# A change to a kernel

A Trainium2 kernel in raw Bass. Each change is traced through the code before it is run; then its result is given, and at the end why.

## The inputs

From the reference program:

~~~python
kernel_name = 'mk_macaron_d1_jaxref_r8_05fe4f'
~~~

The reference program's inputs, by name, type and shape:

~~~text
L0_attn_x: float32 [8, 512, 128]
L0_attn_Wq: float32 [128, 128]
L0_attn_Wk: float32 [128, 64]
L0_attn_Wv: float32 [128, 64]
L0_attn_Wo: float32 [128, 128]
L0_attn_head_scales: float32 [8]
L0_attn_head_dirs: float32 [8, 3]
L0_ffn_gate_w: float32 [16, 128]
L0_ffn_w1: float32 [16, 128, 512]
L0_ffn_w2: float32 [16, 512, 128]
~~~

## The kernel

This version passes the check below. Parts that the changes do not touch are left out, as marked.

~~~python
from contextlib import ExitStack
import numpy as np
import concourse.bass as bass
from concourse import mybir
F32 = mybir.dt.float32
BF16 = mybir.dt.bfloat16
I32 = mybir.dt.int32
ALU = mybir.AluOpType
ACT = mybir.ActivationFunctionType
X = mybir.AxisListType.X
P = 128
B, T, D = 8, 512, 128
TOKENS = B * T
TILES = TOKENS // P
TB = T // P
H, KV, HD = 8, 4, 16
G = H // KV
SINKS = 4
E, FF = 16, 512
CAP = 320
PAIRS = E // 2
HALF = P // 2
PC = 2 * CAP // P
FC = FF // P
ROW = D + 4
MEAN, RSTD, WEIGHT, TOKEN = D, D + 1, D + 2, D + 3
NOWHERE = 8000.0
EPS = 1e-5
SCALE = 0.25
MASKED = -1e30
PITCH = 32
KR = HD + 1
QBUF = 3
SG = 32
SR = G * SG
PAYS = 4
# ... lines 37 to 40 left out
    def add(name, a):
        a = np.ascontiguousarray(a, np.float32).reshape(P, -1)
        tabs[name] = a
        cols[name] = a.shape[1]
# ... lines 45 to 61 left out
    def addh(name, a):
        tabs16[name] = np.ascontiguousarray(a, np.float32).reshape(P, -1)
        cols16[name] = tabs16[name].shape[1]
# ... lines 65 to 83 left out
    def __init__(self, sem):
        self.sem, self.base, self.local, self.turn = sem, 0, 0, None
    def enter(self, turn, per):
        self.base, self.local, self.turn, self.per = self.value(), 0, turn, per
    def leave(self, turns):
        assert self.local == self.per, (self.sem, self.local, self.per)
        self.base, self.local, self.turn = self.base + turns * self.per, 0, None
    def value(self):
        at = self.base + self.local
        return at if self.turn is None else self.turn * self.per + at
    def up(self):
        self.local += 1
        return self.value()
class Bank:
    def __init__(self):
        self.last = None
    def take(self, eng, i, sem, reads, wait=lambda eng, s, value: eng.wait_ge(s, value)):
        if self.last is not None:
            s, value, at = self.last
            v = value(at if isinstance(at, int) == isinstance(i, int) else i - 1)
            if not isinstance(v, int) or v > 0:
                wait(eng, s, v)
        self.last = (sem, reads, i)
    def drain(self, eng, i):
        s, value, at = self.last
        eng.wait_ge(s, value(at if isinstance(at, int) else i - 1))
def macaron(nc, x, Wq, Wk, Wv, Wo, head_scales, head_dirs, gate_w, w1, w2, out):
    cf, at, ch, ath = constants()
# ... lines 112 to 114 left out
    slots_d = [nc.dram_tensor(f"slots{i}", (E * CAP, ROW), F32, kind="Internal").ap() for i in range(2)]
    x1_d = nc.dram_tensor("x1", (TOKENS, D), F32, kind="Internal").ap()
# ... lines 117 to 124 left out
    with ctx:
        def sb(name, shape, dt=F32):
            return ctx.enter_context(nc.sbuf_tensor(name, shape, dt))
        def sem(name):
            return ctx.enter_context(nc.semaphore(name))
        cft = sb("cft", [P, cf.shape[1]])
        cht = sb("cht", [P, ch.shape[1]], BF16)
        tab = {k: cft[:, a:b] for k, (a, b) in at.items()}
        tab16 = {k: cht[:, a:b] for k, (a, b) in ath.items()}
        ident, identb = tab["ident"], tab16["identb"]
        cos4 = tab["cos"].rearrange("p (t d) -> p t d", t=TB)
        sin4 = tab["sin"].rearrange("p (t d) -> p t d", t=TB)
# ... lines 137 to 209 left out
        sc = [ctx.enter_context(nc.psum_tensor(f"sc{i}", [P, 2, 512], F32)) for i in range(2)]
        b4, b5, b6, b7 = (ctx.enter_context(nc.psum_tensor(f"b{i}", [P, 512], F32)) for i in (4, 5, 6, 7))
        hid = [sc[0][:, 0, 0:CAP], sc[0][:, 1, 0:CAP], sc[1][:, 0, 0:CAP], sc[1][:, 1, 0:CAP]]
        yps = [b6[:, 0:CAP], b7[:, 0:CAP]]
        tables_in = sem("tables_in")
# ... lines 215 to 258 left out
        a_turned = sem("a_turned")
        a_xnT = sem("a_xnT")
        a_qkv = sem("a_qkv")
        a_qkv_copied = sem("a_qkv_copied")
        a_roped = sem("a_roped")
        a_bent = sem("a_bent")
        a_first = sem("a_first")
        a_sinks = sem("a_sinks")
        q_cleared = sem("q_cleared")
        a_vs = sem("a_vs")
        a_vsink = sem("a_vsink")
        qk_turned = sem("qk_turned")
        qk_copied = sem("qk_copied")
        v_copied = sem("v_copied")
        s_ready = sem("s_ready")
        s_maxed = sem("s_maxed")
        sink_ready = sem("sink_ready")
        nm_ready = sem("nm_ready")
        nm_turned = sem("nm_turned")
        nm_copied = sem("nm_copied")
        sinks_cleared = sem("sinks_cleared")
        ps_diff = sem("ps_diff")
        ps_exp = sem("ps_exp")
        ps_turned = sem("ps_turned")
        ps_copied = sem("ps_copied")
        st_ready = sem("st_ready")
        st_exp = sem("st_exp")
        pv_ready = sem("pv_ready")
        u_copied = sem("u_copied")
        u_turned = sem("u_turned")
        o_normed = sem("o_normed")
        o_turned = sem("o_turned")
        o_copied = sem("o_copied")
        wo_ready = sem("wo_ready")
        x_added = sem("x_added")
        N_WEIGHTS = 8
        ST = TB - 1
        def wait(eng, s, value):
            if not isinstance(value, int) or value > 0:
                eng.wait_ge(s, value)
        def wait_apart(eng, s, value):
            if isinstance(value, int):
                return wait(eng, s, value)
            value = eng.to_reg(value)
            eng.wait_ge(tables_in, 48)
            eng.wait_ge(s, value)
        def has(i, n):
            return not isinstance(i, int) or 0 <= i < n
        def sweep(eng, step, start, lo, hi, stop, counts=()):
            for i in range(start, lo):
                step(i)
            with eng.Fori(lo, hi) as i:
                for c, per in counts:
                    c.enter(i - lo, per)
                step(i)
            for c, per in counts:
                c.leave(hi - lo)
            for i in range(hi, stop):
                step(i)
        def sweep2(eng, step, start, lo, hi, stop, counts=()):
            for i in range(start, lo):
                step(i, i // 2, i % 2)
            with eng.Fori(lo // 2, hi // 2) as j:
                for c, per in counts:
                    c.enter(j - lo // 2, per)
                for u in range(2):
                    step(j * 2 + u, j, u)
            for c, per in counts:
                c.leave((hi - lo) // 2)
            for i in range(hi, stop):
                step(i, i // 2, i % 2)
        E_LO, E_HI = 1, PAIRS - 1
        E2_LO, E2_HI = 2, PAIRS - 2
        HALVES = (range(0, TB // 2), range(TB // 2, TB))
        LAST = 2 * B - 1
        def scattered_of(b):
            return scattered[b % PAYS], 16 * TB * ((B + b) // PAYS)
        def tiles(n, k):
            return xall[:, bass.ds(n, k), :]
        def rotate(v, link, bb, u, done):
            half, h = HD // 2, H + KV
            two = slice(2 * u, 2 * u + 2)
            roped = qk[bb % QBUF][:, two, :, 0:HD]
            v.tensor_tensor(roped, qkv[:, two], cos4[:, two].unsqueeze(2).to_broadcast([P, 2, h, HD]), ALU.mult)
            v.tensor_tensor(rtmp[:, two, :, 0:half], qkv[:, two, :, half:], sin4[:, two, 0:half].unsqueeze(2).to_broadcast([P, 2, h, half]), ALU.mult)
            link(v.tensor_tensor(rtmp[:, two, :, half:], qkv[:, two, :, 0:half], sin4[:, two, half:].unsqueeze(2).to_broadcast([P, 2, h, half]), ALU.mult))
            v.tensor_tensor(roped, roped, rtmp[:, two], ALU.add).then_inc(done, 1)
        block = ctx.enter_context(nc.Block())
        @block.sync
        def _(sp):
            def load(b):
                wait(sp, x_in[b % 2], 16 * (b // 2))
                sp.dma_start(xall[:, TB * b:TB * (b + 1), :], x_b[b]).then_inc(x_in[b % 2], 16)
            load(0)
            sp.dma_start(cft[:, :], cf_d).then_inc(tables_in, 16)
            sp.dma_start(gw[:, :], gate_w).then_inc(tables_in, 16)
            sp.dma_start(cht[:, :], ch_d).then_inc(tables_in, 16)
            load(1)
            load(2)
            sp.wait_ge(fresh_made, 2)
            for a in range(PAIRS):
                sp.dma_start(slots_p[0][a], fresh[:]).then_inc(fresh_out[0], 16)
            for b in range(3, B):
                load(b)
            for i in range(2):
                sp.dma_start(w1s[i][:, :], w1[i]).then_inc(w1_in[i], 16)
                sp.dma_start(w2s[i][:], w2_e[i]).then_inc(w2_in[i], 16)
            for g in range(G):
                sp.dma_start(wqkv[:, KV * HD * g:KV * HD * (g + 1)].rearrange("p (j d) -> p j d", d=HD),
                             Wq.rearrange("c (j g d) -> c g j d", g=G, d=HD)[:, g]).then_inc(weights_in, 16)
            sp.dma_start(wqkv[:, D:D + KV * HD], Wk).then_inc(weights_in, 16)
            sp.dma_start(wqkv[:, D + KV * HD:2 * D], Wv).then_inc(weights_in, 16)
            sp.dma_start(wo[:, :], Wo).then_inc(weights_in, 16)
            for g in range(G):
                heads = slice(KV * g, KV * (g + 1))
                sp.dma_start(dirs[:, heads, :], head_dirs[g:H:G, :].unsqueeze(0).to_broadcast([P, KV, 3])).then_inc(weights_in, 16)
            sp.dma_start(hs_in[:, :], head_scales.unsqueeze(0).to_broadcast([P, H])).then_inc(weights_in, 16)
            sp.dma_start(x1_d, x_rows).then_inc(x_copied, 16)
            def experts(phase):
# ... lines 378 to 382 left out
                def step(p):
# ... lines 384 to 391 left out
                    if last_pair and phase == 1:
                        return
                    nxt = 0 if last_pair else p * 2 + 2
                    sp.wait_ge(e_hid, (g * 2 + 1) * FC)
                    sp.dma_start(w1s[0][:, :], w1[bass.ds(nxt, 1)].rearrange("e p f -> (e p) f")).then_inc(w1_in[0], 16)
# ... lines 397 to 420 left out
        def _(pe):
            mm, turn = nc.tensor.matmul, nc.tensor.transpose
            bank4, bank5, bank6, bank7 = Bank(), Bank(), Bank(), Bank()
            def warm(n, into=sc[1][:, 1, :]):
                for _ in range(n):
                    mm(into, identb, cht[:, 0:512], start=True, stop=True)
            pe.wait_ge(tables_in, 48)
            bank6.take(pe, 0, gw_copied, lambda i: 1)
            turn(b6[:, 0:E], gw[:, :], ident[0:E, 0:E]).then_inc(gw_turned, 1)
            def r_turn(g, i, g_of, bank, ps, normed, ts=range(TB)):
                bank.take(pe, i, r_xnT, lambda i: g_of(i) + 1)
                for t in ts:
                    pe.wait_ge(r_xn, normed + (t + 1))
                    last = turn(ps[:, P * t:P * (t + 1)], xn[:, t, :], ident)
                last.then_inc(r_turned, 1)
            def r_logit(g, i, g_of, bank, ps, ts=range(TB)):
                pe.wait_ge(r_xnT, g + 1)
                bank.take(pe, i, r_diff, lambda i: g_of(i) + 1)
                for t in ts:
                    last = mm(ps[:, E * t:E * (t + 1)], xnT[:, t, :], gwT[:, :], start=(t == ts[0]), stop=(t == ts[-1]), skip_group_check=True)
                last.then_inc(r_logits, 1)
            def r_ranks(g, i, g_of, bank, ps, ts=range(TB)):
                n = len(ts)
                pe.wait_ge(r_onehot, g + 1)
                bank.take(pe, i, r_based, lambda i: g_of(i) + 1)
                mm(ps[:, 0:n * E], tab16["upto"], onehot[:, ts[0]:ts[0] + n].rearrange("p t e -> p (t e)"), start=True, stop=False, skip_group_check=True)
                for t in range(n):
                    last = mm(ps[:, E * (t + 1):E * (n + 1)].rearrange("p (t e) -> p t e", e=E), tab16["ones"],
                              onehot[:, ts[0] + t:ts[0] + t + 1, :].to_broadcast([P, n - t, E]), start=False, stop=(t == n - 1), skip_group_check=True)
                last.then_inc(r_rank, 1)
            def route_step(k):
                if has(k + 1, B):
                    r_turn(k + 1, k, lambda i: i + 1, bank4, b4, (k + 1) * TB)
                if has(k, B):
                    r_ranks(k, k, lambda i: i, bank7, b7)
                if has(k + 1, B):
                    r_logit(k + 1, k, lambda i: i + 1, bank5, b5)
            for k in range(-1, B):
                route_step(k)
            def experts(phase):
                g0 = PAIRS * phase
                def turn_in(p):
                    g = p + g0
                    wait(pe, e_rows, (max(g - 2, g0) if isinstance(p, int) else g - 2) * PC)
                    for c in range(PC):
                        pe.wait_ge(e_xn, g * PC + (c + 1))
                        last = turn(b4[:, P * c:P * (c + 1)] if c < 4 else b5[:, 0:P], en[:, c, :], ident)
                    last.then_inc(e_turned, 1)
                def up(p, a):
                    g = p + g0
                    pe.wait_ge(w1_in[a], (g + 1) * 16)
                    if a == 0:
                        pe.wait_ge(e_xT, g + 1)
                    for f in range(FC):
                        wait(pe, e_gelu, (g * 2 + a - 1) * FC + f + 1)
                        mm(hid[f], w1s[a][:, P * f:P * (f + 1)], enT[:, :, HALF * a:HALF * (a + 1)],
                           start=True, stop=True).then_inc(e_hid, 1)
                def down(p, a):
                    g = p + g0
                    pe.wait_ge(w2_in[a], (g + 1) * 16)
                    wait(pe, e_yT[a], g)
                    for f in range(FC):
                        pe.wait_ge(e_gelu, (g * 2 + a) * FC + f + 1)
                        last = mm(yps[a], w2s[a][:, f, :], hT[a][:, f, :], start=(f == 0), stop=(f == FC - 1))
                    last.then_inc(e_yps[a], 1)
                def turn_back(p):
                    g = p + g0
                    for a in range(2):
                        pe.wait_ge(e_yT[a], g + 1)
                    if has(p + 2, PAIRS):
                        pe.wait_ge(e_xT, g + 3)
                    else:
                        pe.wait_ge(e_rows, g * PC)
                    for c in range(PC):
                        last = turn(b4[:, P * c:P * (c + 1)] if c < 4 else b5[:, 0:P], yT[:, c, :], ident)
                    last.then_inc(e_back, 1)
                def step(p):
# ... lines 498 to 529 left out
            def a_turn(bb, b):
                bank6.take(pe, bb, a_xnT, lambda bb: bb + 1)
                for t in range(TB):
                    pe.wait_ge(a_xn, bb * TB + (t + 1))
                    last = turn(b6[:, P * t:P * (t + 1)], an[:, t, :], ident)
                last.then_inc(a_turned, 1)
            def a_project(bb, b, half):
                pe.wait_ge(a_xnT, bb + 1)
                bank, ps = (bank7, b7) if bb == 0 and half else (bank6, b6)
                bank.take(pe, bb, a_qkv_copied, lambda bb: bb * 2 + half + 1)
                for u in range(2):
                    last = mm(ps[:, 2 * D * u:2 * D * (u + 1)], anT[:, 2 * half + u, :], wqkv[:, :],
                              start=(u == 0), stop=(u == 1), skip_group_check=True)
                last.then_inc(a_qkv, 1)
            def turn_sinks(n, t, bb):
                bank4.take(pe, n, ps_copied, lambda n: bb * ST + t)
                pe.wait_ge(ps_exp, bb * ST + t)
                turn(b4[0:SR, (G + 1) * P:(G + 2) * P], psk[t % 2][:].rearrange("p g r -> p (g r)"), ident).then_inc(ps_turned, 1)
            def turn_qk(n, t, bb, alone):
                pe.wait_ge(a_bent, bb + 2 if bb else t // 2 + 1)
                if alone:
                    bank4.take(pe, n, qk_copied, lambda n: n + 1)
                for i in range(G + 1):
                    last = turn(b4[:, P * i:P * (i + 1)], qk[bb % QBUF][:, t, KV * i:KV * (i + 1), :].rearrange("p j w -> p (j w)"), ident)
                last.then_inc(qk_turned, 1)
            def masks(n, t, h, more):
                if more:
                    pe.wait_ge(s_maxed, (n + 1) * 2 + h + 1)
                lo = 0 if t else 1
                for jj in range(2):
                    bank = sc[h][:, jj, :].rearrange("p (b g q) -> p b g q", b=2, g=G)
                    mm(bank[:, lo:], identb, tab16["turned_window"].rearrange("p (b q) -> p b q", b=2)[:, lo:].unsqueeze(2).to_broadcast([P, 2 - lo, G, P]),
                       start=True, stop=False, skip_group_check=True)
            def scores_wait(n, h):
                pe.wait_ge(qk_copied, n + 1)
                wait(pe, st_exp, n * 2 + h - 3)
                if n == 1 and h == 0:
                    pe.wait_ge(s_maxed, 1)
            def score(t, j, g):
                lo = 0 if t else P
                at = slice(PITCH * j, PITCH * j + HD)
                bank = sc[j // 2][:, j % 2, :].rearrange("p (g k) -> p g k", g=G)
                return mm(bank[:, g, lo:2 * P], qkT[at, t, g, :], qkT[at, t - 1:t + 1, G, :] if t else qkT[at, t, G, :],
                          start=(g == 0), stop=(g == G - 1), skip_group_check=True)
            def turned_score(n, t, j, kb):
                at = slice(PITCH * j, PITCH * j + KR)
                bank = sc[j // 2][:, j % 2, :].rearrange("p (b g q) -> p b g q", b=2, g=G)
                return mm(bank[:, kb], qkT[at, t - 1 + kb, G, :], qmT[n % 2][at, :, :], start=False, stop=(kb == 1), skip_group_check=True)
            def cross(n, t, h, m, u):
                if has(n, TILES):
                    scores_wait(n, h)
                if has(m, TILES):
                    pe.wait_ge(nm_copied, m + 1)
                for i in range(2):
                    for jj in range(2):
                        if has(n, TILES):
                            last_s = score(t, 2 * h + jj, i)
                        if has(m, TILES) and (u or i):
                            last_t = turned_score(m, u, 2 * (1 - h) + jj, i)
                if has(n, TILES):
                    last_s.then_inc(s_ready, 1)
                if has(m, TILES):
                    last_t.then_inc(st_ready, 1)
            def sink_scores(t, b):
                b0 = b
                bank7.take(pe, b, ps_diff, lambda b: b * ST + t)
                cols = b7[:, 0:H * SINKS].rearrange("p (h s) -> p h s", s=SINKS)
                if t == 1:
                    mm(cols, identb, tab16["sink1"].unsqueeze(1).to_broadcast([P, H, SINKS]), start=True, stop=False, skip_group_check=True)
                pe.wait_ge(a_sinks, b0 + 1)
                for g in range(G):
                    last = mm(cols[:, KV * g:KV * (g + 1)], qkT[:, t, g, :], kd[b0 % 2][:, :, :], start=(t > 1 and g == 0), stop=(g == G - 1), skip_group_check=True)
                last.then_inc(sink_ready, 1)
            def turn_max(n):
                pe.wait_ge(nm_ready, n + 1)
                bank6.take(pe, n, nm_copied, lambda n: n + 1)
                for g in range(G):
                    last = turn(b6[:, P * g:P * (g + 1)], qk[n // TB % QBUF][:, n % TB, KV * g:KV * (g + 1), :].rearrange("p j w -> p (j w)"), ident)
                last.then_inc(nm_turned, 1)
            def sink_values(b):
                bank7.take(pe, b, a_vsink, lambda b: b + 1, wait_apart)
                pe.wait_ge(v_copied, b * TB + 1)
                mm(b7[0:SR, 0:P], tab["repeat"][0:SINKS, :],
                   vaug[0:SINKS, 0].rearrange("p j c -> p (j c)"), start=True, stop=True).then_inc(a_vs, 1)
            def values(n, t):
                pe.wait_ge(v_copied, n + 1)
                wait(pe, u_copied, n)
                wait(pe, o_normed, n)
                pe.wait_ge(st_exp, n * 2 + 2)
                first = 0 if t else 1
                for kb in range(first, 2):
                    for j in range(KV):
                        last = mm(b5[2 * HD * j:2 * HD * (j + 1), 0:G * P], vaug[:, t - 1 + kb, j, :],
                                  probs[t % 2][:, j, kb].rearrange("p g q -> p (g q)"),
                                  start=(kb == first), stop=(t == 0 and kb == 1), skip_group_check=True)
                if not t:
                    last.then_inc(pv_ready, 1)
            def sink_product(t, bb):
                pe.wait_ge(ps_copied, bb * ST + t)
                pe.wait_ge(a_vsink, bb + 1)
                for j in range(KV):
                    own = slice(2 * HD * j, 2 * HD * (j + 1))
                    last = mm(b5[own, 0:G * P], vsink[bb % 2][:, own], pskT[:].rearrange("r g q -> r (g q)"), start=False, stop=True, skip_group_check=True)
                last.then_inc(pv_ready, 1)
            def turn_sums(n):
                pe.wait_ge(u_copied, n + 1)
                for g in range(G):
                    last = turn(b5[:, P * (G + g):P * (G + g + 1)], ou[:, g, :], ident)
                last.then_inc(u_turned, 1)
            def turn_out(n):
                pe.wait_ge(o_normed, n + 1)
                bank4.take(pe, n, o_copied, lambda n: n + 1)
                turn(b4[:, 0:P], on[:, :], ident).then_inc(o_turned, 1)
            def project(n):
                bank4.take(pe, n, x_added, lambda n: n + 1)
                mm(b4[:, 0:D], oT[:, :], wo[:, :], start=True, stop=True).then_inc(wo_ready, 1)
            def step(b):
                for t in range(TB):
# ... lines 648 to 675 left out
                    if t == 3 and b != -1 and has(b + 3, B):
                        a_turn(b + 3, b)
                        if isinstance(b, int) and b < -1:
                            warm(2 if b == -3 else 5)
                    if has(k, TILES):
                        masks(k, t, 0, has(c, TILES))
# ... lines 682 to 704 left out
            def closing():
                full, late = LAST - 1, (LAST, LAST + 1)
                masks(TILES - 1, TB - 1, 1, False)
                cross(TILES, 0, 0, TILES - 1, TB - 1)
                turn_sums(TILES - 2)
# ... lines 710 to 713 left out
                sink_product(TB - 1, B - 1)
                turned, logits, ranks = sc[1][:, 0, :], sc[0][:, 0, :], sc[0][:, 1, :]
                bank_t, bank_l, bank_r = Bank(), Bank(), Bank()
                project(TILES - 2)
# ... lines 718 to 739 left out
        def _(act):
            act.wait_ge(gw_turned, 1)
            nc.scalar.copy(gwT[:, :], b6[:, 0:E]).then_inc(gw_copied, 1)
            def normalise(n0, dst, r, nb, done, which=range(TB)):
                for t in which:
                    nc.scalar.activation(dst[:, t, :], tiles(n0 + t, 1).rearrange("p a d -> p (a d)"), ACT.Identity,
                                         scale=r[:, t:t + 1], bias=nb[:, t:t + 1]).then_inc(done, 1)
            def r_norm_wait(g):
                wait_apart(act, r_turned, min(g, LAST))
                wait_apart(act, r_shift, g + 1)
            def r_copy(g, ps=b4, ts=range(TB)):
                act.wait_ge(r_turned, g + 1)
                wait(act, r_logits, min(g, LAST))
                nc.scalar.copy(xnT[:, ts[0]:ts[-1] + 1].rearrange("p t c -> p (t c)"), ps[:, P * ts[0]:P * (ts[-1] + 1)]).then_inc(r_xnT, 1)
            def r_exps(g, ts=range(TB)):
                act.wait_ge(r_diff, g + 1)
                some = slice(ts[0], ts[-1] + 1)
                nc.scalar.activation(lexp[:, some].rearrange("p t e -> p (t e)"), ldiff[:, some].rearrange("p t e -> p (t e)"), ACT.Exp).then_inc(r_exp, 1)
            def r_pay(b, ts=range(TB)):
                act.wait_ge(*scattered_of(b))
                nc.scalar.copy(pay[b % PAYS][:, ts[0]:ts[-1] + 1, 0:D], tiles(b * TB + ts[0], len(ts))).then_inc(r_payx, 1)
            def route_step(k):
                if has(k + 1, B):
                    r_norm_wait(k + 1)
                    normalise((k + 1) * TB, xn, rstd[k + 1], nbias, r_xn)
                    r_copy(k + 1)
                if has(k, B):
                    r_exps(k)
                    act.wait_ge(x_in[k % 2], 16 * (k // 2 + 1))
                    wait(act, scattered[k % PAYS], 16 * TB * (k // PAYS))
                    nc.scalar.copy(pay[k % PAYS][:, :, 0:D], tiles(k * TB, TB)).then_inc(r_payx, 1)
            for k in range(-1, B):
                route_step(k)
            def experts(phase):
                g0 = PAIRS * phase
                nc.scalar.activation(ready[:, phase:phase + 1], tab["ident"][:, 0:1], ACT.Gelu_apprx_tanh)
                def gelus(p, a):
                    g = p + g0
                    wait(act, e_yps[a], g)
                    for f in range(FC):
                        act.wait_ge(e_hid, (g * 2 + a) * FC + f + 1)
                        nc.scalar.activation(hT[a][:, f, :], hid[f], ACT.Gelu_apprx_tanh).then_inc(e_gelu, 1)
                def y_copy(p, a):
                    g = p + g0
                    act.wait_ge(e_yps[a], g + 1)
                    wait(act, e_back, g)
                    nc.scalar.copy(yT[:, :, HALF * a:HALF * (a + 1)], yps[a].rearrange("p (c q) -> p c q", c=PC)).then_inc(e_yT[a], 1)
                def step(p):
                    if has(p, PAIRS):
                        gelus(p, 0)
                    if has(p - 1, PAIRS):
                        y_copy(p - 1, 1)
                    if has(p, PAIRS):
                        gelus(p, 1)
                        y_copy(p, 0)
# ... lines 795 to 798 left out
            def a_norm_wait(bb):
                wait_apart(act, a_turned, bb)
                wait_apart(act, a_shift, bb + 1)
            def qkv_copy(bb, half):
                act.wait_ge(a_qkv, bb * 2 + half + 1)
                wait(act, a_roped, bb * 2 - 1)
                if bb == 1 and not half:
                    act.wait_ge(a_first, 1)
                bank = b7 if bb == 0 and half else b6
                ps = bank[:, :].rearrange("p (u h d) -> p u h d", u=2, d=HD)
                nc.scalar.copy(qkv[:, 2 * half:2 * half + 2], ps[:, :, 0:H + KV])
                nc.scalar.copy(vall[:, bass.ds(bb * TB + 2 * half, 2)].rearrange("p u k d -> p u (k d)"),
                               bank[:, :].rearrange("p (u c) -> p u c", u=2)[:, :, D + KV * HD:]).then_inc(a_qkv_copied, 1)
            def sums_copy(f):
                act.wait_ge(pv_ready, f + 1)
                wait(act, u_turned, f)
                nc.scalar.copy(ou[:].rearrange("p g q -> p (g q)"), b5[:, 0:G * P]).then_inc(u_copied, 1)
            def sinks_copy(e, turned):
                act.wait_ge(ps_turned, turned)
                wait(act, pv_ready, e)
                nc.scalar.copy(pskT[0:SG, 0, :], b4[0:SG, (G + 1) * P:(G + 2) * P])
                nc.scalar.copy(pskT[SG:SR, 1, :], b4[SG:SR, (G + 1) * P:(G + 2) * P]).then_inc(ps_copied, 1)
            def out_copy(f):
                act.wait_ge(o_turned, f + 1)
                wait(act, wo_ready, f)
                nc.scalar.copy(oT[:, :], b4[:, 0:P]).then_inc(o_copied, 1)
            def qk_copy(d, td):
                act.wait_ge(qk_turned, d + 1)
                nc.scalar.copy(qkT[:, td].rearrange("p i q -> p (i q)"), b4[:, 0:(G + 1) * P]).then_inc(qk_copied, 1)
            def exps(k, t, h):
                act.wait_ge(st_ready, k * 2 + h + 1)
                wait(act, pv_ready, k - 1)
                if t:
                    nc.scalar.activation(probs[t % 2][:, 2 * h:2 * h + 2].rearrange("p j b g q -> p j (b g q)"),
                                         sc[h][:], ACT.Exp).then_inc(st_exp, 1)
                else:
                    nc.scalar.activation(probs[0][:, 2 * h:2 * h + 2, 1].rearrange("p j g q -> p j (g q)"),
                                         sc[h][:, :, G * P:2 * G * P], ACT.Exp).then_inc(st_exp, 1)
            def max_copy(c, tc):
                act.wait_ge(nm_turned, c + 1)
                nc.scalar.copy(qmT[c % 2][:].rearrange("p g q -> p (g q)"), b6[:, 0:G * P]).then_inc(nm_copied, 1)
            def sink_exps(tc, b):
                act.wait_ge(ps_diff, b * ST + tc)
                wait(act, ps_turned, b * ST + tc - 2)
                nc.scalar.activation(psk[tc % 2][:, :, 0:KV * SINKS].rearrange("p g (k s) -> p g k s", s=SINKS),
                                     psd[:].rearrange("p (g k) s -> p g k s", g=G), ACT.Exp).then_inc(ps_exp, 1)
            def anT_copy(bb):
                act.wait_ge(a_turned, bb + 1)
                wait(act, a_qkv, bb * 2)
                nc.scalar.copy(anT[:].rearrange("p t c -> p (t c)"), b6[:, :]).then_inc(a_xnT, 1)
            def step(b):
                for t in range(TB):
                    k = b * TB + t
                    d, e, f = k + 2, k - 1, k - 2
                    td, te = (t + 2) % TB, (t - 1) % TB
                    if has(e, TILES):
                        exps(e, te, 1)
                    if has(k, TILES):
                        max_copy(k, t)
                    if has(d, TILES):
                        qk_copy(d, td)
                    if has(e, TILES) and te:
                        sinks_copy(e, (b + (t - 1) // TB) * ST + te)
                    if has(k, TILES) and t:
                        sink_exps(t, b)
                    if t == 3 and b != -1 and has(b + 3, B):
                        anT_copy(b + 3)
                    if t == 0 and has(b - 2, B):
                        normalise((b - 2) * TB, xn, rstd[0], nbias, r_xn, (2, 3))
                    if t == 3 and b == B - 1:
                        normalise((b - 1) * TB, xn, rstd[0], nbias, r_xn, (2, 3))
                    if (t, b) in ((2, -1), (3, -1)):
                        qkv_copy(1, t - 2)
                    if (t, b) == (1, 0):
                        qkv_copy(2, 0)
                    if has(k, TILES):
                        exps(k, t, 0)
                    if (t, b) == (0, -2) or t == 0 and b > 0 and has(b + 2, B):
                        qkv_copy(b + 2, 0)
                    if has(f, TILES):
                        out_copy(f)
                    if has(e, TILES):
                        sums_copy(e)
                    if t == 1 and b != -1 and has(b + 2, B):
                        qkv_copy(b + 2, 1)
                    if t == 1 and has(b - 2, B):
                        r_exps(b - 2 + B)
                    if t == 1 and b != -1 and has(b + 3, B):
                        a_norm_wait(b + 3)
                        normalise((b + 3) * TB, an, arstd, anbias, a_xn, (0, 1))
                    if (t, b) == (3, -1):
                        a_norm_wait(2)
                        normalise(2 * TB, an, arstd, anbias, a_xn)
                    if (t, b) == (0, 0):
                        anT_copy(2)
                    if t == 2 and has(b - 2, B):
                        r_pay(b - 2)
                    if t == 2 and b != -1 and has(b + 3, B):
                        normalise((b + 3) * TB, an, arstd, anbias, a_xn, (2, 3))
                    if t == (3 if b < B - 1 else 2) and has(b - 1, B):
                        r_norm_wait(b - 1 + B)
                        normalise((b - 1) * TB, xn, rstd[0], nbias, r_xn, (0, 1))
                    if t == 0 and has(b - 2, B):
                        r_copy(b - 2 + B, b6)
                    if t == 3 and b == B - 1:
                        r_copy(b - 1 + B, b6)
            def closing():
                turned = sc[1][:, 0, :]
                exps(TILES - 1, TB - 1, 1)
                sinks_copy(TILES - 1, B * ST)
# ... lines 909 to 928 left out
        def _(dve):
            v = nc.vector
            chain = Count(vec_chain)
            def link(ins, wait=wait):
                ins.then_inc(vec_chain, 1)
                wait(dve, vec_chain, chain.up())
            def mark(ins):
                ins.then_inc(vec_chain, 1)
                return chain.up()
            def need(value):
                wait(dve, vec_chain, value)
            def fresh_ranks():
                v.tensor_copy(base[:, :], tab["base"])
                link(v.tensor_copy(tok_now[:, :], tab["token"]))
            def stats_of(n0, st, ts, at=0):
                for t in ts:
                    ins = v.bn_stats(st[:, at + t, :], tiles(n0 + t, 1).rearrange("p a d -> p (a d)"))
                return ins
            def means(n0, st, m, ve, done, ts=range(TB), now=None):
                some = slice(ts[0], ts[-1] + 1)
                ins = stats_of(n0, st, ts if now is None else now)
                link(ins, wait_apart)
                for t in ts:
                    ins = v.bn_aggr(m[:, t, :], st[:, t, :])
                link(ins)
                v.tensor_scalar(ve[:, some], m[:, some, 1], EPS, None, ALU.add).then_inc(done, 1)
            def shift(m, r, nb, done, ts=range(TB)):
                some = slice(ts[0], ts[-1] + 1)
                v.scalar_tensor_tensor(nb[:, some], m[:, some, 0], -1.0, r[:, some], ALU.mult, ALU.mult).then_inc(done, 1)
            def r_shift_of(g, s, ts=range(TB)):
                dve.wait_ge(r_rstd, g + 1)
                wait(dve, r_xn, min(g, LAST) * TB)
                shift(mv[s], rstd[s], nbias, r_shift, ts)
            def r_route(g, s, n, before, ps, ts=range(TB)):
# ... lines 963 to 966 left out
                need(largest)
                v.tensor_tensor(ldiff[:, some], logits, lmax[:, some].unsqueeze(2).to_broadcast([P, n_ts, E]), ALU.subtract).then_inc(r_diff, 1)
                dve.wait_ge(r_diff, g + 1)
                candidates = mark(v.scalar_tensor_tensor(cand[:, some], ldiff[:, some], 0.0, tab["descend"].unsqueeze(1).to_broadcast([P, n_ts, E]), ALU.is_equal, ALU.mult))
                need(candidates)
                chosen = mark(v.tensor_reduce(first[:, some], cand[:, some], X, ALU.max))
                need(chosen)
                v.tensor_tensor(onehot[:, some], cand[:, some], first[:, some].unsqueeze(2).to_broadcast([P, n_ts, E]), ALU.is_equal).then_inc(r_onehot, 1)
                wait(dve, scattered[s], before)
                v.tensor_copy(pay[s][:, some, MEAN], mv[n][:, some, 0])
# ... lines 977 to 979 left out
            def r_place(g, s, ps=b7, ts=range(TB)):
# ... lines 981 to 984 left out
                placed = mark(v.tensor_tensor(place[:, some], ps[:, 0:n_ts * E].rearrange("p (t e) -> p t e", e=E),
                                              base[:, :].unsqueeze(1).to_broadcast([P, n_ts, E]), ALU.add))
                v.tensor_scalar(limit[:, some], first[:, some], -float(CAP), float((E + 1) * CAP), ALU.mult, ALU.add)
                need(placed)
# ... lines 989 to 999 left out
            def r_means(k):
                dve.wait_ge(x_in[k % 2], 16 * (k // 2 + 1))
                means(k * TB, stats, mv[k], veps[k], r_var)
# ... lines 1003 to 1021 left out
            def experts(phase):
                g0 = PAIRS * phase
                def norm(p):
                    g = p + g0
                    dve.wait_ge(rows_in, (g + 1) * 16)
                    wait(dve, e_turned, g)
                    for c in range(PC):
                        r = rows[:, bass.ds(p, 1), c, :].rearrange("p a w -> p (a w)")
                        v.tensor_scalar(en[:, c, :], r[:, 0:D], r[:, MEAN:MEAN + 1], r[:, RSTD:RSTD + 1], ALU.subtract, ALU.mult).then_inc(e_xn, 1)
                def copy_in(p):
                    g = p + g0
                    dve.wait_ge(e_turned, g + 1)
                    wait(dve, e_hid, g * (2 * FC))
                    v.tensor_copy(enT[:, 0:4, :].rearrange("p c q -> p (c q)"), b4[:, :])
                    v.tensor_copy(enT[:, 4, :], b5[:, 0:P]).then_inc(e_xT, 1)
                def add_back(p, u, before):
                    g = p + g0
                    wait(dve, e_scattered[u], before * (16 * PC))
                    r = rows[:, bass.ds(p, 1)].rearrange("p a c w -> p (a c) w")
                    v.tensor_copy(ytok[u][:, :], r[:, :, TOKEN])
                    dve.wait_ge(e_back, g + 1)
                    for c in range(PC):
                        v.scalar_tensor_tensor(yrow[u][:, c, :], b4[:, P * c:P * (c + 1)] if c < 4 else b5[:, 0:P],
                                               r[:, c, WEIGHT:WEIGHT + 1], r[:, c, 0:D], ALU.mult, ALU.add).then_inc(e_rows, 1)
                def step(p, j, u):
                    if has(p + 1, PAIRS):
                        norm(p + 1)
                        copy_in(p + 1)
                    if has(p - 1, PAIRS):
                        add_back(p - 1, (u + 1) % 2, j + (u - 1) + g0 // 2)
                sweep2(dve, step, -1, E2_LO, E2_HI, PAIRS + 1)
            experts(0)
            dve.wait_ge(weights_in, 16 * N_WEIGHTS)
            v.tensor_scalar(wqkv[:, 0:D], wqkv[:, 0:D], SCALE, None, ALU.mult)
            v.tensor_scalar(hs4[:, :].rearrange("p (g j) -> p g j", g=G), hs_in[:, :].rearrange("p (j g) -> p g j", g=G), 1.0 / SCALE, None, ALU.mult).then_inc(weights_scaled, 1)
            dve.wait_ge(weights_scaled, 1)
            fresh_ranks()
            def maxima(n, t, h):
                if t == 1 and h == 0:
                    dve.wait_ge(nm_ready, n)
                wait_apart(dve, s_ready, n * 2 + h + 1)
                lo = 0 if t else P
                for i in range(H // 2):
                    head = KV * (i % G) + 2 * h + i // G
                    ins = v.tensor_tensor_reduce(junk[:, H // 2 * h + i, lo:], sc[h][:, i // G, 2 * P * (i % G) + lo:2 * P * (i % G + 1)], tab16["window"][:, lo:],
                                                 scale=1.0, scalar=MASKED, op0=ALU.add, op1=ALU.max, accum_out=mx[:, head:head + 1])
                ins.then_inc(s_maxed, 1)
            sinks = b7[:, 0:H * SINKS].rearrange("p (h s) -> p h s", s=SINKS)
            def split_max(n, t, b):
                dve.wait_ge(s_maxed, n * 2 + 2)
                most = qk[n // TB % QBUF][:, t, 0:H, HD]
                if t:
                    dve.wait_ge(sink_ready, b * ST + t)
                    link(v.tensor_reduce(nsink[:, :], sinks, X, ALU.max, negate=True))
                    ins = v.scalar_tensor_tensor(most, mx[:, :], -1.0, nsink[:, :], ALU.mult, ALU.min)
                else:
                    ins = v.tensor_scalar(most, mx[:, :], -1.0, None, ALU.mult)
                ins.then_inc(nm_ready, 1)
            def sink_diff(t, b):
                wait(dve, ps_exp, b * ST + t - 1)
                dve.wait_ge(nm_ready, b * TB + t + 1)
                v.tensor_tensor(psd[:], sinks, qk[b % QBUF][:, t, 0:H, HD].unsqueeze(2).to_broadcast([P, H, SINKS]), ALU.add).then_inc(ps_diff, 1)
            def bend(bb, ts):
                q3 = qk[bb % QBUF][:, ts, 0:H, 0:3]
                n = ts.stop - ts.start
                d4 = dirs[:].unsqueeze(1).to_broadcast([P, n, H, 3])
                link(v.tensor_tensor(dprod[:, ts], q3, d4, ALU.mult))
                link(v.tensor_reduce(dsum[:, ts], dprod[:, ts], X, ALU.add))
                link(v.tensor_tensor(dscaled[:, ts], dsum[:, ts], hs4[:, :].unsqueeze(1).to_broadcast([P, n, H]), ALU.mult))
                link(v.tensor_tensor(dprod[:, ts], dscaled[:, ts].unsqueeze(3).to_broadcast([P, n, H, 3]), d4, ALU.mult))
                v.tensor_tensor(q3, q3, dprod[:, ts], ALU.add).then_inc(a_bent, 1)
            def first_batch():
                dve.wait_ge(q_cleared, 2 * QBUF)
                dve.wait_ge(a_qkv_copied, 1)
                rotate(v, link, 0, 0, a_first)
                dve.wait_ge(a_first, 1)
                bend(0, slice(0, TB // 2))
                dve.wait_ge(a_roped, 1)
                bend(0, slice(TB // 2, TB))
            def add(n):
                dve.wait_ge(wo_ready, n + 1)
                xf = tiles(n, 1).rearrange("p a d -> p (a d)")
                v.tensor_tensor(xf, b4[:, 0:D], xf, ALU.add).then_inc(x_added, 1)
            def output(n):
                dve.wait_ge(u_turned, n + 1)
                o5 = b5[:, G * P:2 * G * P].rearrange("p (g j u d) -> p g j u d", g=G, u=2, d=HD)
                link(v.reciprocal(rden[:], o5[:, :, :, 1, 0]))
                wait(dve, o_turned, n)
                v.tensor_tensor(on[:, :].rearrange("p (j g d) -> p g j d", g=G, d=HD), o5[:, :, :, 0],
                                rden[:].unsqueeze(3).to_broadcast([P, G, KV, HD]), ALU.mult).then_inc(o_normed, 1)
            def r_means_half(h):
                dve.wait_ge(x_added, (B - 1) * TB + HALVES[h][-1] + 1)
                dve.wait_ge(r_xn, LAST * TB)
                means((B - 1) * TB, stats, mv[1], veps[1], r_var, HALVES[h])
            def sink_rows(bb):
                dve.wait_ge(a_vs, bb + 1)
                wait(dve, pv_ready, (bb - 1) * TB)
                v.tensor_tensor(vsink[bb % 2][:, :], b7[0:SR, 0:P], tab["own_kv"][0:SR, :], ALU.mult).then_inc(a_vsink, 1)
            def step(b):
                for t in range(TB):
# ... lines 1122 to 1143 left out
                    if has(c, TILES) and tc:
                        sink_diff(tc, b)
                    if t == (3 if b < B - 1 else 2) and has(b - 1, B):
                        r_shift_of(b - 1 + B, 0)
                    if (t, b) == (3, -1):
# ... lines 1149 to 1162 left out
                    if t == 0 and has(b + 3, B):
                        dve.wait_ge(x1_in, (b + 4) * 16)
                        wait(dve, a_xn, (b + 3) * TB)
                        means((b + 3) * TB, astats, amv, aveps, a_var, now=(2, 3) if b > 0 else None)
                    if t == 3 and has(b + 1, B):
                        sink_rows(b + 1)
                if b == B - 1:
                    r_means_half(0)
            def closing():
                logits, ranks = sc[0][:, 0, :], sc[0][:, 1, :]
                output(TILES - 2)
                r_route(LAST - 1, (B - 2) % PAYS, 0, scattered_of(B - 2)[1], b7)
# ... lines 1175 to 1190 left out
        def _(pool):
            gp = nc.gpsimd
            chain = Count(pool_chain)
            def link(ins):
                ins.then_inc(pool_chain, 1)
                pool.wait_ge(pool_chain, chain.up())
            gp.memset(fresh[:, :, 0:TOKEN], 0.0).then_inc(fresh_made, 1)
# ... lines 1198 to 1203 left out
            def rstds(g, ve, r, var, done):
                pool.wait_ge(var, g + 1)
                gp.tensor_tensor(r[:, :], ve[:, :], nhalf[:, 0], ALU.pow).then_inc(done, 1)
            def rstds_of_two(g):
                pool.wait_ge(r_var, g + 2)
                gp.tensor_tensor(rstd_b[:, g:g + 2], veps_b[:, g:g + 2], nhalf[:], ALU.pow).then_inc(r_rstd, 2)
            def scatter(g, s, phase, which=range(TB)):
                wait_apart(pool, r_slots, g + 1)
                wait_apart(pool, r_payx, g + 1)
                for t in which:
                    gp.indirect_dma_start(out=slots_d[phase], out_offset=bass.IndirectOffsetOnAxis(ap=slot_i[s][:, t:t + 1], axis=0),
                                          in_=pay[s][:, t, :], in_offset=None, bounds_check=E * CAP - 1, oob_is_err=False).then_inc(scattered[s], 16)
            for k in range(3):
                rstds(k, veps[k], rstd[k], r_var, r_rstd)
# ... lines 1218 to 1229 left out
            def experts(phase):
                g0 = PAIRS * phase
                to = out_rows if phase else x1_d
                def step(p, j, u):
                    for c in range(PC):
                        wait_apart(pool, e_rows, (p + g0) * PC + (c + 1))
                        gp.indirect_dma_start(out=to, out_offset=bass.IndirectOffsetOnAxis(ap=ytok[u][:, c:c + 1], axis=0),
                                              in_=yrow[u][:, c, :], in_offset=None, bounds_check=TOKENS - 1, oob_is_err=False).then_inc(e_scattered[u], 16)
                sweep2(pool, step, 0, E2_LO, E2_HI, PAIRS)
            pool.wait_ge(x_copied, 16)
            experts(0)
            def rope(bb, u):
                if u or bb:
                    pool.wait_ge(q_cleared, 2 * QBUF)
                    if not bb:
                        pool.wait_ge(a_bent, 1)
                    wait(pool, nm_turned, (bb - QBUF + 1) * TB)
                    pool.wait_ge(a_qkv_copied, bb * 2 + u + 1)
                    rotate(gp, link, bb, u, a_roped)
            def sink_keys(bb):
                pool.wait_ge(qk_copied, bb * TB + 1)
                wait(pool, sink_ready, (bb - 1) * ST)
                gp.tensor_tensor(kd[bb % 2][:], qkT[:, 0, G, 0:SINKS].unsqueeze(1).to_broadcast([P, KV, SINKS]),
                                 tab["own_rows"].unsqueeze(2).to_broadcast([P, KV, SINKS]), ALU.mult).then_inc(a_sinks, 1)
            def step(b):
                for t in range(TB):
# ... lines 1256 to 1274 left out
                    if t == (2 if b != -1 else 3) and has(b + 2, B):
                        wait(pool, nm_ready, k + 2 if b >= 0 else 0)
                        rope(b + 2, 1)
                    if t == 3 and b == B - 1:
                        scatter(b - 2 + B, (b - 2) % PAYS, 1)
            def rstds_of_half(h):
                ts = HALVES[h]
                pool.wait_ge(r_var, LAST + h + 1)
                gp.tensor_tensor(rstd[1][:, ts[0]:ts[-1] + 1], veps[1][:, ts[0]:ts[-1] + 1], nhalf[:, 0, ts[0]:ts[-1] + 1], ALU.pow).then_inc(r_rstd, 1)
            def closing():
                rstds_of_half(0)
                scatter(LAST - 1, (B - 2) % PAYS, 1, (0, 1, 2))
                rstds_of_half(1)
                scatter(LAST - 1, (B - 2) % PAYS, 1, (3,))
                for h in range(2):
                    scatter(LAST + h, (B - 1) % PAYS, 1, HALVES[h])
# ... lines 1291 to 1295 left out
_INS = ["L0_attn_x", "L0_attn_Wq", "L0_attn_Wk", "L0_attn_Wv", "L0_attn_Wo", "L0_attn_head_scales", "L0_attn_head_dirs",
        "L0_ffn_gate_w", "L0_ffn_w1", "L0_ffn_w2"]
def kernel(**inputs):
# ... lines 1299 to 1304 left out
    for name in _INS:
        a = _np.ascontiguousarray(inputs[name])
        arrays[f"in_{name}"] = a
        args.append(nc.dram_tensor(f"in_{name}", a.shape, _mybir.dt.from_np(a.dtype), kind="ExternalInput").ap())
    out = nc.dram_tensor("out", (B, T, D), F32, kind="ExternalOutput").ap()
# ... lines 1310 to 1313 left out
~~~

## The check

Each version is built for the chip and then run in the instruction-level simulator with its race detector on. The run must end, and the outputs must be finite and agree with the reference within bounds. A version can fail by a data race, a semaphore race, a deadlock, NaN or inf, wrong values, a read of memory that it has not written, or a refusal by the build. The simulator fills memory that was never written with NaN and refuses most reads of bytes that still belong to an earlier tile.

## Change 1, to the kernel above

~~~diff
--- before.py
+++ after.py
@@ -283,6 +283,8 @@
         ps_copied = sem("ps_copied")
         st_ready = sem("st_ready")
         st_exp = sem("st_exp")
+        s_first = sem("s_first")
+        st_masked = sem("st_masked")
         pv_ready = sem("pv_ready")
         u_copied = sem("u_copied")
         u_turned = sem("u_turned")
@@ -343,6 +345,8 @@
             v.tensor_tensor(rtmp[:, two, :, 0:half], qkv[:, two, :, half:], sin4[:, two, 0:half].unsqueeze(2).to_broadcast([P, 2, h, half]), ALU.mult)
             link(v.tensor_tensor(rtmp[:, two, :, half:], qkv[:, two, :, 0:half], sin4[:, two, half:].unsqueeze(2).to_broadcast([P, 2, h, half]), ALU.mult))
             v.tensor_tensor(roped, roped, rtmp[:, two], ALU.add).then_inc(done, 1)
+        def masked_of(n, h):
+            return 2 * (n // TB * (TB - 1) + n % TB) + h + 1
         block = ctx.enter_context(nc.Block())
         @block.sync
         def _(sp):
@@ -556,7 +560,7 @@
                 if more:
                     pe.wait_ge(s_maxed, (n + 1) * 2 + h + 1)
                 lo = 0 if t else 1
-                for jj in range(2):
+                for jj in (0, 1) if t == TB - 1 else (1,):
                     bank = sc[h][:, jj, :].rearrange("p (b g q) -> p b g q", b=2, g=G)
                     mm(bank[:, lo:], identb, tab16["turned_window"].rearrange("p (b q) -> p b q", b=2)[:, lo:].unsqueeze(2).to_broadcast([P, 2 - lo, G, P]),
                        start=True, stop=False, skip_group_check=True)
@@ -580,6 +584,8 @@
                     scores_wait(n, h)
                 if has(m, TILES):
                     pe.wait_ge(nm_copied, m + 1)
+                    if u < TB - 1:
+                        pe.wait_ge(st_masked, masked_of(m, 1 - h))
                 for i in range(2):
                     for jj in range(2):
                         if has(n, TILES):
@@ -834,6 +840,11 @@
                 else:
                     nc.scalar.activation(probs[0][:, 2 * h:2 * h + 2, 1].rearrange("p j g q -> p j (g q)"),
                                          sc[h][:, :, G * P:2 * G * P], ACT.Exp).then_inc(st_exp, 1)
+            def mask_first(n, t, h):
+                act.wait_ge(s_first, (n + 1) * 2 + h + 1)
+                lo = 0 if t else 1
+                bank = sc[h][:, 0, :].rearrange("p (b g q) -> p b g q", b=2, g=G)
+                nc.scalar.copy(bank[:, lo:], tab16["turned_window"].rearrange("p (b q) -> p b q", b=2)[:, lo:].unsqueeze(2).to_broadcast([P, 2 - lo, G, P])).then_inc(st_masked, 1)
             def max_copy(c, tc):
                 act.wait_ge(nm_turned, c + 1)
                 nc.scalar.copy(qmT[c % 2][:].rearrange("p g q -> p (g q)"), b6[:, 0:G * P]).then_inc(nm_copied, 1)
@@ -855,6 +866,8 @@
                         exps(e, te, 1)
                     if has(k, TILES):
                         max_copy(k, t)
+                        if t < TB - 1:
+                            mask_first(k, t, 0)
                     if has(d, TILES):
                         qk_copy(d, td)
                     if has(e, TILES) and te:
@@ -877,6 +890,8 @@
                         qkv_copy(b + 2, 0)
                     if has(f, TILES):
                         out_copy(f)
+                    if has(k, TILES) and t < TB - 1:
+                        mask_first(k, t, 1)
                     if has(e, TILES):
                         sums_copy(e)
                     if t == 1 and b != -1 and has(b + 2, B):
@@ -1065,6 +1080,8 @@
                     head = KV * (i % G) + 2 * h + i // G
                     ins = v.tensor_tensor_reduce(junk[:, H // 2 * h + i, lo:], sc[h][:, i // G, 2 * P * (i % G) + lo:2 * P * (i % G + 1)], tab16["window"][:, lo:],
                                                  scale=1.0, scalar=MASKED, op0=ALU.add, op1=ALU.max, accum_out=mx[:, head:head + 1])
+                    if i == G - 1:
+                        ins.then_inc(s_first, 1)
                 ins.then_inc(s_maxed, 1)
             sinks = b7[:, 0:H * SINKS].rearrange("p (h s) -> p h s", s=SINKS)
             def split_max(n, t, b):
~~~

### Trace

1. The diff, hunk by hunk.
   - Two new semaphores: `s_first`, `st_masked`.
   - New helper `masked_of(n, h)`, a count with three masked tiles per batch of four.
   - `masks`: PE writes the mask into both banks of `sc[h]` only at t = 3, otherwise only into bank jj = 1.
   - `cross`: for u < 3, PE waits `st_masked` before the `turned_score` matmuls of tile m, half 1 - h.
   - New ScalarE `mask_first`: waits `s_first`, copies `turned_window` into `sc[h][:, 0]`, increments `st_masked`.
   - ACT `step`: `mask_first(k, t, 0)` after `max_copy`, and `mask_first(k, t, 1)` after `out_copy`, both for t < 3.
   - `maxima`: the instruction with i = 1 increments `s_first`.

2. Which scores fill the bank before the mask of tile n? `masks(n, ...)` waits `s_maxed` at `(n + 1) * 2 + h + 1`, the count after `maxima(n + 1, h)`. `scores_wait(n, h)` waits `st_exp` at `n * 2 + h - 3`, the count after `exps(n - 2, h)`. For one half the order is therefore scores of n+1, maxima of n+1, mask of n, turned scores of n, exp of n, scores of n+2. The mask of tile n lands on the bits left by scores of tile n+1.

3. Do the written bits make `turned_score` add to a mask written by ScalarE? The Trainium skill's PSUM page says that ScalarE writes leave the bits alone, and that a matmul without the first flag adds where a bit is set and overwrites where it is clear. So every column masked must carry a bit from the last scores.
   - Mask at t = 0: the last scores are those of t = 1, with lo = 0. g = 0 with `start=True` clears the bank and sets columns 0..255; g = 1 sets 256..511. The mask covers b = 1, columns 256..511, all set.
   - Mask at t = 1 or 2: the last scores are those of t = 2 or 3, again all 512 columns. The mask covers 0..511, all set.
   - Mask at t = 3: the last scores are those of the next batch's t = 0, with lo = 128. They set only 128..255 and 384..511, so 0..127 and 256..383 stay clear. Here `(0, 1) if t == TB - 1` keeps the PE mask with `start=True`, which sets all bits.
   The score output is on 128 query partitions and the turned output on 128 key partitions, so all four quadrants are covered. `warm` touches `sc[1][:, 1, :]`, not a jj = 0 bank. The seed is nonzero, which the page calls unsafe unless the bit state is known; the state is known here, and the add keeps the mask.

4. Is the mask itself unchanged? The copy has the same source and destination patterns as the old matmul by the identity: [128, 2-lo, 2, 128], with a zero step on g. bf16 converted to fp32 gives the same values. The output is four-byte in PSUM and the input is in SBUF, both legal for ScalarE. At lo = 1 there are 256 columns, within one bank. `cht` was loaded under `tables_in`; PE waits 48 there before `gw_turned`, for which ACT waits first.

5. Does `s_first` cover the reads of bank 0? In `maxima`, `sc[h][:, i // G, ...]` with G = 2 reads bank 0 for i = 0, 1 and bank 1 for i = 2, 3. The increment sits on i = 1, and VectorE is a strict FIFO. Instruction i = 3 carries `s_maxed`, so no instruction has two increments. Each call of `maxima(n, h)` adds one, so tile n+1, half h, is `(n + 1) * 2 + h + 1`: 3 and 4 for n = 0, 63 and 64 for n = 30. Both match the waits.

6. Can two engines meet in one PSUM bank? During `mask_first` VectorE may still read `sc[h][:, 1]`, a different bank. PE's earlier scores into bank 0 precede the maxima through `s_ready`, hence also the copy. PE's next write to bank 0 is `turned_score`, held by `st_masked`; `exps` then waits `st_ready`. PE's mask of bank 1 waits the full `s_maxed`. Every pair on bank 0 is thus ordered through a completed increment.

7. Do the `st_masked` counts agree? ACT issues half 0 then half 1 for t = 0, 1, 2. Tile 0 gives 1, 2; tile 2 gives 5, 6; tile 4 gives `2 * (1 * 3 + 0) + 1` = 7, 8; tile 30 gives `2 * (7 * 3 + 2) + 1` = 47, 48. `cross` waits `masked_of(m, 1 - h)`, and the turned heads `2 * (1 - h) + jj` lie in `sc[1 - h]`, the same half. At u = 3 there is no wait, and ACT makes no increment.

8. Can the new ACT waits close a cycle? `mask_first(k, t, 0)` needs `maxima(k + 1, 0)`, thus scores (k+1, 0). These need `qk_copied` k+2, made by `qk_copy` in ACT step k-1, and `exps(k - 1, 0)`, also in step k-1. `qk_copy(k + 2)` now waits behind the mask, but only scores of k+2 need it.

9. `mask_first(k, t, 1)` needs scores (k+1, 1), which need `exps(k - 1, 1)`, at the head of ACT step k, and the turned scores sharing their `cross`. Those turned scores need `mask_first(k, t, 0)` and `max_copy(k)`, both earlier in ACT. `out_copy(k - 2)` also precedes the second mask. `sums_copy(k - 1)` follows it; `closing` on DVE begins with `output(TILES - 2)`, which suggests `output(k - 2)` in a step, fed by the previous step's copy. The DVE and PE `step` lines that fix their exact order are left out, so no cycle can be shown from what is printed.

10. Does the symbolic arithmetic or semaphore supply fail? `masked_of` uses `//` and `%` on n, as does `qk[n // TB % QBUF]`. Two semaphores are added; the total cannot be formed, since declarations are left out.

11. Weighing. The riskiest new access is the `start=False` turned matmul onto a bank whose mask ScalarE wrote. It is closed by `start=(g == 0)` and lo = 0 in the preceding scores of tile n+1, with t = 3 left to PE. The remaining doubt is the order of left-out DVE lines around the two new ACT waits. The forecast is a pass.

Verdict before the run: it passes the check (chance of passing: 83 in 100).

### Result

The version passed the check. It also gave the right result on a Trainium2 chip.

## Why change 1 passed

A near version produced NaN or inf:

~~~text
NonfiniteError: dt.float32@sc0_set:[[1024, 128], [1, 1024]]_acted has 15 nonfinite elements, 0.011444091796875%
~~~

From that version to this one (the hunks that bear on the fault; 2 others are left out):

~~~diff
--- before.py
+++ after.py
@@ -559,7 +561,8 @@
                     pe.wait_ge(s_maxed, (n + 1) * 2 + h + 1)
                 lo = 0 if t else 1
-                bank = sc[h][:, 1, :].rearrange("p (b g q) -> p b g q", b=2, g=G)
-                mm(bank[:, lo:], identb, tab16["turned_window"].rearrange("p (b q) -> p b q", b=2)[:, lo:].unsqueeze(2).to_broadcast([P, 2 - lo, G, P]),
-                   start=True, stop=False, skip_group_check=True)
+                for jj in (0, 1) if t == TB - 1 else (1,):
+                    bank = sc[h][:, jj, :].rearrange("p (b g q) -> p b g q", b=2, g=G)
+                    mm(bank[:, lo:], identb, tab16["turned_window"].rearrange("p (b q) -> p b q", b=2)[:, lo:].unsqueeze(2).to_broadcast([P, 2 - lo, G, P]),
+                       start=True, stop=False, skip_group_check=True)
             def scores_wait(n, h):
                 pe.wait_ge(qk_copied, n + 1)
@@ -582,5 +585,6 @@
                 if has(m, TILES):
                     pe.wait_ge(nm_copied, m + 1)
-                    pe.wait_ge(st_masked, m * 2 + 2 - h)
+                    if u < TB - 1:
+                        pe.wait_ge(st_masked, masked_of(m, 1 - h))
                 for i in range(2):
                     for jj in range(2):
@@ -864,5 +867,6 @@
                     if has(k, TILES):
                         max_copy(k, t)
-                        mask_first(k, t, 0, has(k + 1, TILES))
+                        if t < TB - 1:
+                            mask_first(k, t, 0)
                     if has(d, TILES):
                         qk_copy(d, td)
@@ -887,6 +891,6 @@
                     if has(f, TILES):
                         out_copy(f)
-                    if has(k, TILES):
-                        mask_first(k, t, 1, has(k + 1, TILES))
+                    if has(k, TILES) and t < TB - 1:
+                        mask_first(k, t, 1)
                     if has(e, TILES):
                         sums_copy(e)
~~~

The weak point is a nonzero seed written by ScalarE under `start=False` matmuls. The Trainium skill's PSUM page decides the case: ScalarE writes leave the written-bits alone, and a matmul without the first flag adds where the bit is set and overwrites where it is clear.

For t = 0, 1, 2 the preceding scores belong to t = 1, 2, 3, where `lo = 0 if t else P` gives 0. They set all 512 columns, so the copied mask is added to. For t = 3 the preceding scores, where a next tile exists, are of the next batch's t = 0. `start=(g == 0)` clears the bank, and only columns 128..255 and 384..511 are set again. `for jj in (0, 1) if t == TB - 1 else (1,)` therefore keeps the PE mask there.

The near version called `mask_first` at every t. At t = 3, `turned_score` overwrote the mask in columns 0..127 and 256..383, and `exps` took unmasked scores, likely overflowing to inf. The message fits: `sc0`, 128 by 1024, is the whole-tile read `sc[h][:]` used when t is nonzero, and 15 of 131072 is 0.01144%. It does not name the tile or the writer.

The trace in hindsight. The forecast was right. Step 3 decided it: it found the clear columns 0..127 and 256..383 and the `start=True` mask kept for t = 3, and the near run, which lacked that PE mask in bank 0, failed.

Two statements are too wide, without harm to the forecast. Step 8 says that only the scores of k+2 need `qk_copy(k + 2)`; but `bank4.take(pe, n, qk_copied, lambda n: n + 1)` makes the next taker of bank 4 wait for that copy, and `sink_keys` waits on `qk_copied` too. Steps 2 and 3 speak of the scores of tile n+1 for every tile, but tile 31 has none; its bank 0 is masked by PE all the same. The counts hold: `s_first` 3, 4 and 63, 64; `masked_of` 5, 6 for tile 2, 7, 8 for tile 4 and 47, 48 for tile 30.

Step 9 relies on the left-out PE and DVE `step` lines and infers DVE's order from `closing`. The pass settles that doubt for the built program: no deadlock. Step 10's semaphore total also rested on left-out lines, and the build accepted it. The chip result is reported separately as right.

To carry over. When a PSUM seed moves from a matmul to ScalarE, list for every loop position which columns the last TensorE write left with the bit set, with special care where a shorter tile with `start=True` came before.
